# Vector engine's row-maximum pass over the attention scores: a fused add-and-max reduction for one unit of pair 2

A Trainium2 kernel in raw Bass, reviewed for correctness before it was run.

## The reference

~~~python
import numpy as np
import jax
import jax.numpy as jnp
def _softmax(x, axis=-1):
    return jax.nn.softmax(x, axis=axis)
def _gelu(x):
    return jax.nn.gelu(x, approximate=True)
def _silu(x):
    return jax.nn.silu(x)
def _sigmoid(x):
    return jax.nn.sigmoid(x)
def _layernorm(x, axis=-1, eps=1e-05):
    m = jnp.mean(x, axis=axis, keepdims=True)
    v = jnp.var(x, axis=axis, keepdims=True)
    return (x - m) / jnp.sqrt(v + eps)
def _scatter_add(tgt, idx, src, axis=0):
    return tgt.at[idx].add(src)
def _segment_sum(src, seg, n):
    return jax.ops.segment_sum(src, seg, n)
kernel_name = 'mk_prb_d1_jaxref_r4_6e888b'
def setup_inputs(seed: int=0):
    np.random.seed(seed)
    _w = jnp.asarray
    def _L0_attn_setup():
        import jax, jax.numpy as jnp
        import numpy as np
        D_MODEL = 256
        N_HEADS = 16
        HEAD_DIM = D_MODEL // N_HEADS
        BATCH = 2
        SEQ = 512
        def _alibi_bias(seq_len, n_heads, dtype):
            slopes = 1.0 / 2.0 ** (jnp.arange(n_heads, dtype=dtype) / n_heads)
            rel = jnp.arange(seq_len, dtype=dtype)[None, :] - jnp.arange(seq_len, dtype=dtype)[:, None]
            return slopes[:, None, None] * rel[None, :, :]
        key = jax.random.key(seed)
        ks = jax.random.split(key, 9)
        s = 0.02
        return {'x': jax.random.normal(ks[0], (BATCH, SEQ, D_MODEL), dtype=jnp.float32), 'Wq': jax.random.normal(ks[1], (D_MODEL, D_MODEL), dtype=jnp.float32) * s, 'bq': jnp.zeros((D_MODEL,), dtype=jnp.float32), 'Wk': jax.random.normal(ks[2], (D_MODEL, D_MODEL), dtype=jnp.float32) * s, 'bk': jnp.zeros((D_MODEL,), dtype=jnp.float32), 'Wv': jax.random.normal(ks[3], (D_MODEL, D_MODEL), dtype=jnp.float32) * s, 'bv': jnp.zeros((D_MODEL,), dtype=jnp.float32), 'Wo': jax.random.normal(ks[4], (D_MODEL, D_MODEL), dtype=jnp.float32) * s, 'bo': jnpp_zeros() if False else jnp.zeros((D_MODEL,), dtype=jnp.float32)}
    _L0_attn_in = _L0_attn_setup()
    def _L0_ffn_setup():
        import jax, jax.numpy as jnp
        import numpy as np
        B, T, C = (4, 512, 256)
        E = 8
        K = 2
        H = 352
        HS = 352 * 2
        key = jax.random.key(seed)
        k = jax.random.split(key, 8)
        s = 0.02
        return {'x': jax.random.normal(k[0], (B, T, C), jnp.float32), 'Wg': jax.random.normal(k[1], (C, E), jnp.float32) * s, 'W1': jax.random.normal(k[2], (E, C, H), jnp.float32) * s, 'W2': jax.random.normal(k[3], (E, C, H), jnp.float32) * s, 'W3': jax.random.normal(k[4], (E, H, C), jnp.float32) * s, 'Ws1': jax.random.normal(k[5], (C, HS), jnp.float32) * s, 'Ws2': jax.random.normal(k[6], (C, HS), jnp.float32) * s, 'Ws3': jax.random.normal(k[7], (HS, C), jnp.float32) * s}
    _L0_ffn_in = _L0_ffn_setup()
    _d = {'L0_attn_x': _L0_attn_in['x'], 'L0_attn_Wq': _L0_attn_in['Wq'], 'L0_attn_bq': _L0_attn_in['bq'], 'L0_attn_Wk': _L0_attn_in['Wk'], 'L0_attn_bk': _L0_attn_in['bk'], 'L0_attn_Wv': _L0_attn_in['Wv'], 'L0_attn_bv': _L0_attn_in['bv'], 'L0_attn_Wo': _L0_attn_in['Wo'], 'L0_attn_bo': _L0_attn_in['bo'], 'L0_ffn_Wg': _L0_ffn_in['Wg'], 'L0_ffn_W1': _L0_ffn_in['W1'], 'L0_ffn_W2': _L0_ffn_in['W2'], 'L0_ffn_W3': _L0_ffn_in['W3'], 'L0_ffn_Ws1': _L0_ffn_in['Ws1'], 'L0_ffn_Ws2': _L0_ffn_in['Ws2'], 'L0_ffn_Ws3': _L0_ffn_in['Ws3']}
    _x0 = _d['L0_attn_x']
    _d['L0_attn_x'] = jax.random.normal(jax.random.fold_in(jax.random.key(seed), 1), (8, 1024, 256), dtype=_x0.dtype)
    del _x0
    return _d
def reference(L0_attn_x, L0_attn_Wq, L0_attn_bq, L0_attn_Wk, L0_attn_bk, L0_attn_Wv, L0_attn_bv, L0_attn_Wo, L0_attn_bo, L0_ffn_Wg, L0_ffn_W1, L0_ffn_W2, L0_ffn_W3, L0_ffn_Ws1, L0_ffn_Ws2, L0_ffn_Ws3):
    def _L0_attn_ref(x, Wq, bq, Wk, bk, Wv, bv, Wo, bo):
        import jax, jax.numpy as jnp
        import numpy as np
        D_MODEL = 256
        N_HEADS = 16
        HEAD_DIM = D_MODEL // N_HEADS
        BATCH = 2
        SEQ = 512
        def _alibi_bias(seq_len, n_heads, dtype):
            slopes = 1.0 / 2.0 ** (jnp.arange(n_heads, dtype=dtype) / n_heads)
            rel = jnp.arange(seq_len, dtype=dtype)[None, :] - jnp.arange(seq_len, dtype=dtype)[:, None]
            return slopes[:, None, None] * rel[None, :, :]
        B, S, D = x.shape
        H, Hd = (N_HEADS, HEAD_DIM)
        scale = Hd ** (-0.5)
        Q = (x @ Wq + bq).reshape(B, S, H, Hd)
        K = (x @ Wk + bk).reshape(B, S, H, Hd)
        V = (x @ Wv + bv).reshape(B, S, H, Hd)
        scores = jnp.einsum('bqhd,bkhd->bhqk', Q, K) * scale
        scores = scores + _alibi_bias(S, H, x.dtype)[None]
        attn = jax.nn.softmax(scores, axis=-1)
        out = jnp.einsum('bhqk,bkhd->bqhd', attn, V).reshape(B, S, D)
        return out @ Wo + bo
    def _L0_ffn_ref(x, Wg, W1, W2, W3, Ws1, Ws2, Ws3):
        import jax, jax.numpy as jnp
        import numpy as np
        B, T, C = (4, 512, 256)
        E = 8
        K = 2
        H = 352
        HS = 352 * 2
        b, t, c = x.shape
        xf = x.reshape(-1, c)
        n = xf.shape[0]
        router = xf @ Wg
        top_logits, idx = jax.lax.top_k(router, K)
        probs = jax.nn.softmax(top_logits.astype(jnp.float32), axis=-1).astype(x.dtype)
        w = jnp.zeros((n, E), x.dtype).at[jnp.arange(n)[:, None], idx].add(probs)
        h = jax.nn.silu(jnp.einsum('tc,ech->eth', xf, W1)) * jnp.einsum('tc,ech->eth', xf, W2)
        y = jnp.einsum('eth,ehc,te->tc', h, W3, w)
        y = y.reshape(b, t, c)
        hs = jax.nn.silu(xf @ Ws1) * (xf @ Ws2)
        y = y + (hs @ Ws3).reshape(b, t, c)
        return y
    x = L0_attn_x
    xn = _layernorm(x, axis=-1)
    x = x + _L0_attn_ref(xn, L0_attn_Wq, L0_attn_bq, L0_attn_Wk, L0_attn_bk, L0_attn_Wv, L0_attn_bv, L0_attn_Wo, L0_attn_bo) + _L0_ffn_ref(xn, L0_ffn_Wg, L0_ffn_W1, L0_ffn_W2, L0_ffn_W3, L0_ffn_Ws1, L0_ffn_Ws2, L0_ffn_Ws3)
    return x
_drawn_inputs = setup_inputs
def setup_inputs(seed=0):
    import zlib
    import numpy as np
    out = dict(_drawn_inputs(seed))
    spreads = {'L0_attn_bq': (0.0, 2.0),
     'L0_attn_bk': (0.0, 2.0),
     'L0_attn_bv': (0.0, 0.392),
     'L0_attn_bo': (0.0, 0.1)}
    factors = {'L0_attn_Wq': 8.0,
     'L0_attn_Wk': 8.0,
     'L0_ffn_Wg': 4.662,
     'L0_ffn_W1': 4.072,
     'L0_ffn_W2': 4.033,
     'L0_ffn_W3': 4.029,
     'L0_ffn_Ws1': 3.24,
     'L0_ffn_Ws2': 3.211,
     'L0_ffn_Ws3': 3.213}
    for name, (base, spread) in spreads.items():
        noise = np.random.default_rng([zlib.crc32(name.encode()), seed]).standard_normal(out[name].shape)
        drawn = base * np.exp(spread * noise) if base else spread * noise
        out[name] = jnp.asarray(drawn.astype(out[name].dtype))
    for name, factor in factors.items():
        out[name] = (out[name] * factor).astype(out[name].dtype)
    return out
~~~

## The kernel before

This version passed the check below.

Parts that the change does not touch are left out, as marked.

~~~python
from contextlib import ExitStack
import numpy as np
import concourse.bass as bass
from concourse import mybir
F32 = mybir.dt.float32
F32R = mybir.dt.float32r
I32 = mybir.dt.int32
ALU = mybir.AluOpType
ACT = mybir.ActivationFunctionType
AX = mybir.AxisListType
P = 128
NB, S, D = 8, 1024, 256
N = NB * S
NH, HD = 16, 16
NE, HE = 8, 352
HC = ((0, 128), (128, 128), (256, 96))
GT = 512
NG = N // GT
NT = N // P
BT = 256
NBLK = (2 * N - NE) // BT + NE
NSLOT = NBLK * BT
NCMP = N // BT
NPAIR = NB * NH // 2
NUP = 3 * NBLK
RAW = 4 * HE + 3 * D
W2_AT, W3_AT = 2 * HE, 4 * HE
PIECES = ((0, W2_AT), (W2_AT, W3_AT), (W3_AT, RAW))
SX = 2 * D
SHARED = (((0, SX), (SX, 2 * SX), (2 * SX, 3 * SX)), ((0, SX), (SX, 2 * SX), (2 * SX, 3 * SX)),
          ((0, 4 * P), (4 * P, 6 * P), (6 * P, 10 * P)))
SHARED_LOADS = (3, 3, 7)
SCALE = float(HD) ** -0.5
EPS = 1e-5
AHEAD = 64
FIRST = 5
PAIR_AT = (2, 6, 11, 13)
V_AT = 10
NPAD = 8
UNITS = (0, 2, 5, 7)
CUTS = (0, 352, 672, 2 * 512)
ORDER = "SuSuSuPSuSuSuPSuSuP"
ORDER0 = "SuuSuuSuuPSuSuuSuPSuuSuP"
DOUBLE = (2, 6, 10, 14)
KMAX, KEXP = 52, 54
NPT = 8
SCAT_AT = 26
SEMS = (
    "c_ident c_bor c_wq c_wk c_wv c_w c_ali c_one c_pad c_r x0 x1 x2 x3 xn0 xn1 xn2 qh0 qh1 ql0 ql1 vs0 vs1 op0 op1 op2 op3 md0 md1 mx0 mx1 "
    "vst asd sdw asb ox0 ox1 zero wd xg0 xg1 sc0 sc1 wb0 wb1 wb2 xs0 xs1 xs2 xs3 yr0 yr1 xr0 xr1 oro ga0 ga1 ga2 ga3 res "
    "xt qkmm vmm mxmm smm pv rtmm sct gmm up down sdn "
    "wsplh woh xh qkh vev exp acc1 rte wsh sch sg hh yev och "
    "wspll bq wol st ag ve norm xl qkl mxred m16 mtr rcp rt rtm rtd rtw rts rtp rtc wslv scl hf hl ocl s1 gf fin "
    "nhalf rstd lgc vad pad vcp ones zmem mng mnh mnl nrm wslp xb ya"
).split()
# ... lines 56 to 62 left out
class Order:
    def run(self):
# ... lines 65 to 81 left out
        for g in range(NG):
# ... lines 83 to 91 left out
            for o in range(8):
                if o < 4:
                    self.project_qk(g, o)
                else:
                    self.project_v(g, o - 4)
                if o == 4 and g == 0:
# ... lines 98 to 191 left out
    def attention(self, s, n):
        r, kc = divmod(s, 8)
        if s % 2 == 0:
            i = v = 0
            for c in ORDER if r else ORDER0:
                if c == "S":
                    if r < NPAIR:
                        self.scores(r, kc + i // 4, i // 2 % 2, i % 2)
                    i += 1
                elif c == "u":
                    if n < 32 * NPAIR:
                        self.max_unit(n)
                        n += 1
                else:
                    if v == 1 and kc == (0 if r else 4) and r + 1 < NPAIR:
                        self.max_rows(r + 1)
                    if s >= 2:
# ... lines 209 to 261 left out
    def begin_heads(self): pass
    def scores(self, r, kc, hh, half): pass
    def values(self, r, kc, v): pass
    def heads(self, r, i): pass
# ... lines 266 to 285 left out
class Ring(Order):
# ... lines 287 to 289 left out
    def max_unit(self, n, bank=None):
        if bank is None:
            self.turns.append(("max", n))
    def route(self, i):
        if i == 15:
# ... lines 295 to 301 left out
def pieces(b):
    return PIECES if b < NBLK else SHARED[b - NBLK]
def loads(b):
    return 16 * (b // 3 + 1) if b < NBLK else 16 * (b // 3 + SHARED_LOADS[b - NBLK])
def build(nc, t, out):
    ctx = ExitStack()
    with ctx:
        sem = {n: ctx.enter_context(nc.semaphore("s_" + n)) for n in SEMS}
        def sbuf(stack, name, shape, dt=F32):
            return stack.enter_context(nc.sbuf_tensor(name, shape, dt))
        def dram(name, shape):
            return nc.dram_tensor(name, shape, F32).ap()
        ps = ctx.enter_context(nc.psum_tensor("ps", [P, 8, 512], F32))
# ... lines 315 to 341 left out
        vst = sbuf(ctx, "vst", [P, 4, D])
        mx = sbuf(ctx, "mx", [P, 2, 2, 8, 2])
        m16 = sbuf(ctx, "m16", [P, 2, 2, 8])
        mneg = sbuf(ctx, "mneg", [P, 2, 2, 2, 8])
        mT = sbuf(ctx, "mT", [P, 2, 32])
        xr = sbuf(ctx, "xr", [P, 2, 4, D])
        OPS = sbuf(ctx, "OPS", [P, 12 * S], F32R)
        QO = OPS[:, 0:4 * S].rearrange("p (k n) -> p k n", k=4)
        KO = OPS[:, 4 * S:8 * S].rearrange("p (k n) -> p k n", k=4)
        VB = sbuf(ctx, "VB", [P, 8 * S])
        vb = VB[:, :].rearrange("p (b c n) -> p b c n", b=2, c=8)
        A = ExitStack()
# ... lines 354 to 366 left out
        XH, XL = (sbuf(A, n, [P, 2, 2, GT], F32R) for n in ("XH", "XL"))
# ... lines 368 to 371 left out
        B = ExitStack()
# ... lines 373 to 375 left out
        accs = sbuf(B, "accs", [P, 2, GT])
        asum = sbuf(B, "asum", [P, GT])
        sq = sbuf(B, "sq", [P, HD])
        mone = sbuf(B, "mone", [P, HD])
# ... lines 380 to 393 left out
        C = ExitStack()
        OH, OL = (sbuf(C, n, [P, 2, GT], F32R) for n in ("OH", "OL"))
        sbuf(C, "sparec", [P, 2048])
        WR = [sbuf(C, f"WR{i}c", [P, RAW]) for i in range(3)]
        WB = [sbuf(C, "WB0c", [P, 2 * RAW], F32R)]
# ... lines 399 to 401 left out
        CH = OPS[:, 8192:10240].rearrange("p (b c n) -> p b c n", b=2, c=2)
        CL = OPS[:, 10240:12288].rearrange("p (b c n) -> p b c n", b=2, c=2)
        HH = OPS[:, 0:4096].rearrange("p (s n) -> p s n", s=8)
        HL = OPS[:, 4096:8192].rearrange("p (s n) -> p s n", s=8)
# ... lines 406 to 413 left out
        def pt(n):
            s = n % NPT
            return pta[:, s, :] if s < NPT // 2 else ptb[:, s - NPT // 2, :]
        def xslot(b):
            return xr[:, b // 2 % 2, 2 * (b % 2):2 * (b % 2) + 2, :]
# ... lines 419 to 437 left out
        class Tensor(Order):
# ... lines 439 to 463 left out
            def project_bank(self, i):
                g, o = divmod(i - 3, 8)
                if i >= 3 and o < 4:
                    self.w.wait_ge("qkh", 4 * g + o + 1)
                    self.w.wait_ge("qkl", 4 * g + o + 1)
                elif i >= 3:
                    self.w.wait_ge("vev", 4 * g + o - 3)
# ... lines 471 to 485 left out
            def ring_bank(self, what, i):
                at = ring.turns.index((what, i))
                if at >= 4:
                    was, j = ring.turns[at - 4]
                    if was == "max":
                        self.w.wait_ge("mxred", j + 1)
                    else:
                        self.w.wait_ge("rtc", j + 1)
                else:
                    self.w.wait_ge("vev", 4 * NG)
                    if at == 3:
                        self.w.wait_ge("mxred", ring.turns[0][1])
                return 4 + at % 4
            def max_unit(self, n, bank=None):
                r, u = divmod(n, 32)
                hh, i, half = 1 - u // 2 % 2, u // 4, u % 2
                k, h0 = r % 4, 64 * hh
                self.w.wait_ge(f"op{k}", 256 * (r // 4 + 1))
                if bank is None:
                    bank = self.ring_bank("max", n)
                else:
                    self.w.wait_ge("mxred", n)
                self.mm(ps[:, bank, :], QO[h0:h0 + KMAX, k, i * P:(i + 1) * P],
                        KO[h0:h0 + KMAX, k, half * GT:(half + 1) * GT], True, True).then_inc(sem["mxmm"], 1)
            def scores(self, r, kc, hh, half):
                k, h0, n = r % 4, 64 * hh, 32 * r + 4 * kc + 2 * hh + half
                self.w.wait_ge(f"op{k}", 256 * (r // 4 + 1))
                self.w.wait_ge(f"mx{r % 2}", 32 * (r // 2 + 1))
                if n < 3:
                    self.w.wait_ge("xh", NG)
# ... lines 516 to 519 left out
            def values(self, r, kc, v):
                b, j = divmod(r, NH // 2)
                for c in range(kc, kc + 2):
                    at = slice(max(CUTS[v] - GT * (c - kc), 0), min(CUTS[v + 1] - GT * (c - kc), GT))
                    if at.start >= at.stop:
                        continue
# ... lines 526 to 528 left out
                    if c == 0:
                        self.w.wait_ge("acc1", r)
                        self.w.wait_ge("xh", NG)
                        self.w.wait_ge("xl", NG)
                    for hh in range(2):
                        for half in range(2):
                            g4 = 2 * hh + half
                            done = self.mm(ps[32 * g4:32 * g4 + 32, 3, at],
                                           vb[:, b % 2, c, 32 * (2 * j + hh):32 * (2 * j + hh) + 32],
                                           pt(n + hh)[:, half * GT:(half + 1) * GT][:, at], c == 0 and v == 0,
                                           c == 7 and v == 2)
                    if at.stop == GT:
# ... lines 541 to 566 left out
            def block_up(self, b, hc):
# ... lines 568 to 575 left out
                if n < 4:
                    self.w.wait_ge("exp", 32 * NPAIR)
                    self.w.wait_ge("acc1", NPAIR)
                    self.w.wait_ge("mxred", 32 * NPAIR)
                self.w.wait_ge("hf", n - 3)
                self.mm3(ps[0:hn, bank, 0:BT], self.operands(xh, xl, wt, h0, hn))
                self.mm3(ps[0:hn, bank, BT:2 * BT], self.operands(xh, xl, wt, W2_AT + h0, hn)).then_inc(sem["up"], 1)
            def block_down(self, b):
                bank, wt = 6 + b % 2, WB[b % 3]
                self.w.wait_ge("wslv", 2 * b + 2)
                if b < 2:
                    self.w.wait_ge("mxred", 32 * NPAIR)
                self.w.wait_ge("yev", b - 1)
                for j in range(2):
                    ks = []
                    for hc in range(3):
                        n, hn, a = 3 * b + hc, HC[hc][1], W3_AT + hc * D
                        self.w.wait_ge("hh", n + 1)
                        self.w.wait_ge("hl", n + 1)
                        ks.append((HH[0:hn, n % 8, j * P:(j + 1) * P], HL[0:hn, n % 8, j * P:(j + 1) * P],
# ... lines 596 to 609 left out
            def shared_up(self, g, j):
# ... lines 611 to 613 left out
                xh, xl = CH[:, k, :, :], CL[:, k, :, :]
                at, up_at, step = ((j % 2) * P, SX + (j % 2) * P, D) if j < 4 else ((j - 4) * 4 * P, 2 * P, P)
                self.w.wait_ge("sch", NBLK + g + 1)
                self.w.wait_ge("scl", NBLK + g + 1)
# ... lines 618 to 624 left out
                if j == 5:
                    gate.then_inc(sem["up"], 1)
                else:
                    gate.then_inc(sem["gmm"], 1)
                    self.w.wait_ge("hf", n - 1)
# ... lines 630 to 633 left out
            def shared_down(self, g):
# ... lines 635 to 644 left out
                for j in range(4):
                    col = slice(j * P, (j + 1) * P)
                    ks = []
                    for i in range(5):
                        n, wt = up_index(g, i), WB[(NBLK + i // 2) % 3]
                        a = 2 * SX + (i % 2) * D if i < 4 else 6 * P
                        self.w.wait_ge("hh", n + 1)
                        self.w.wait_ge("hl", n + 1)
                        ks.append((HH[:, n % 8, col], HL[:, n % 8, col], wt[:, a:a + D], wt[:, RAW + a:RAW + a + D]))
                    out_j = ps[:, 6 + j // 2, (j % 2) * D:(j % 2) * D + D]
                    self.mm3(out_j, ks, False, False)
                    n, wt, a = up_index(g, 5), WB[(NBLK + 2) % 3], 8 * P
                    self.w.wait_ge("hh", n + 1)
                    self.w.wait_ge("hl", n + 1)
                    self.mm(out_j, HH[:, n % 8, col], wt[:, RAW + a:RAW + a + D], False, False)
                    self.mm(out_j, HH[:, n % 8, col], wt[:, a:a + D], False, j % 2 == 1).then_inc(sem["sdn"], 1)
        class Scalar(Order):
# ... lines 662 to 694 left out
            def project_v(self, g, j):
# ... lines 696 to 698 left out
                self.e.copy(vs[:, k, j, :], ps[:, bank, 0:D + NE]).then_inc(sem["vev"], 1)
            def scores(self, r, kc, hh, half):
                m, n = 16 * r + 2 * kc + hh, 32 * r + 4 * kc + 2 * hh + half
                if m % NPT >= NPT // 2:
                    projections_over(self.w)
# ... lines 704 to 732 left out
            def block_up(self, b, hc):
# ... lines 734 to 741 left out
                self.w.wait_ge("hf", n + 1)
                self.e.copy(HH[0:hn, s, 0:BT], hfq[0:hn, k, :]).then_inc(sem["hh"], 1)
            def block_down(self, b):
                k, bank = b % 2, 6 + b % 2
# ... lines 746 to 748 left out
            def group_columns(self, g):
                b = NBLK + g
                self.w.wait_ge("up", NUP + 6 * (g - 1) if g > 1 else 3 * (b - 1))
                self.w.wait_ge("sct", b + 1)
                self.e.copy(CH[:, b % 2, :, :], ps[:, 0:2, :]).then_inc(sem["sch"], 1)
            def o_columns(self, g):
                self.w.wait_ge("sdn", 4 * g)
                self.w.wait_ge("oro", 32 * (g + 1))
                self.e.copy(OH[:, :, :], orow[:, :, :]).then_inc(sem["och"], 1)
            def shared_up(self, g, j):
                n = up_index(g, j)
                s, k, bank = n % 8, n % 2, 2 + 2 * (n % 2)
                self.w.wait_ge("hf", max(n - 1, NUP))
                if j < 5:
                    self.w.wait_ge("gmm", 5 * g + j + 1)
                    self.e.activation(sg[:, k, :], ps[:, bank, :], ACT.Silu).then_inc(sem["sg"], 1)
                else:
                    self.w.wait_ge("up", n + 1)
                    self.e.activation(sg[64:P, k, :], ps[0:64, bank, :], ACT.Silu).then_inc(sem["sg"], 1)
                if n - 8 >= NUP:
                    self.w.wait_ge("sdn", 4 * ((n - 8 - NUP) // 6 + 1))
                else:
                    self.w.wait_ge("down", (n - 8) // 3 + 1)
                self.w.wait_ge("hf", n + 1)
                if j < 5:
                    self.e.copy(HH[:, s, :], hf[:, k, :]).then_inc(sem["hh"], 1)
                else:
                    self.e.copy(HH[64:P, s, :], hf[64:P, k, :]).then_inc(sem["hh"], 1)
        class Vector(Order):
            def __init__(self, e):
                self.e, self.w = e, Turn(e, sem)
                self.routing = self.route_tokens()
            def stats(self, g, half):
                e, k = self.e, g % 2
                self.w.wait_ge(f"x{g % 4}", 16 * (g // 4 + 1))
                for j in (2 * half, 2 * half + 1):
                    q = e.bn_stats(stats[:, k, j, :], xt[:, g % 4, j, :])
                q.then_inc(sem["st"], 1)
                if half:
                    self.w.wait_ge("st", 2 * g + 2)
                    for j in range(4):
                        q = e.bn_aggr(mv[:, k, j, :], stats[:, k, j, :])
                    q.then_inc(sem["ag"], 1)
                    self.w.wait_ge("ag", g + 1)
                    e.tensor_scalar(veps[:, k, :], mv[:, k, :, 1], EPS, None, ALU.add).then_inc(sem["ve"], 1)
            def split_weights(self):
                e = self.e
                self.w.wait_ge("wsplh", 1)
                e.scalar_tensor_tensor(Wqk["l"][:, 0, :, :], Wst[:, 0, :, :], SCALE, Wqk["h"][:, 0, :, :].bitcast(F32),
                                       ALU.mult, ALU.subtract).then_inc(sem["wspll"], 1)
                self.w.wait_ge("wsplh", 2)
                e.tensor_tensor(Wqk["l"][:, 1, :, :], Wst[:, 1, :, :], Wqk["h"][:, 1, :, :].bitcast(F32),
                                ALU.subtract).then_inc(sem["wspll"], 1)
                self.w.wait_ge("wsplh", 3)
                e.tensor_tensor(Wv["l"][:, :, :], Wvst[:, :, :], Wv["h"][:, :, :].bitcast(F32),
                                ALU.subtract).then_inc(sem["wspll"], 1)
            def split_wo(self):
                e = self.e
                self.w.wait_ge("c_w", 64)
                e.tensor_scalar(bqk[:, 0:2], bqk[:, 0:2], SCALE, None, ALU.mult).then_inc(sem["bq"], 1)
                self.w.wait_ge("woh", 1)
                e.tensor_tensor(WoL[:, :, :], Wost, WoH[:, :, :].bitcast(F32), ALU.subtract).then_inc(sem["wol"], 1)
            def norm(self, g, half):
                k, n = g % 2, g % 3
                self.w.wait_ge("rstd", g + 1)
                self.w.wait_ge("xt", g - 2)
                self.w.wait_ge(f"xn{n}", 16 * (g // 3))
                for j in (2 * half, 2 * half + 1):
                    q = self.e.tensor_scalar(xn[:, n, j, :], xt[:, g % 4, j, :], mv[:, k, j, 0:1],
                                             rstd[:, k, j:j + 1], ALU.subtract, ALU.mult)
                q.then_inc(sem["norm"], 1)
            def columns(self, g):
                k, b = g % 2, 2 * (g % 2)
                self.w.wait_ge("vmm", 4 * (g - 1))
                self.w.wait_ge("xh", g + 1)
                self.e.tensor_tensor(XL[:, k, :, :], ps[:, b:b + 2, :], XH[:, k, :, :].bitcast(F32),
                                     ALU.subtract).then_inc(sem["xl"], 1)
            def project_qk(self, g, o):
                k, bank = g % 2, 4 + (8 * g + o) % 3
                self.w.wait_ge("bq", 1)
                self.w.wait_ge(f"ql{k}", 16 * (g // 2))
                self.w.wait_ge("qkh", 4 * g + o + 1)
                self.e.scalar_tensor_tensor(qkL[:, k, o, :], ps[:, bank, :], bqk[:, o:o + 1],
                                            qkH[:, k, o, :].bitcast(F32), ALU.add, ALU.subtract
                                            ).then_inc(sem["qkl"], 1)
            def max_unit(self, n, bank=None):
                r, u = divmod(n, 32)
                hh, i, half = 1 - u // 2 % 2, u // 4, u % 2
                bank = ring.bank("max", n) if bank is None else bank
                if u // 2 not in DOUBLE or r < 3:
                    self.w.wait_ge("mxmm", n + 1)
                    self.e.reduce_max(mx[:, r % 2, hh, i, half:half + 1], ps[:, bank, :], AX.X).then_inc(sem["mxred"], 1)
                elif half:
                    self.w.wait_ge("mxmm", n + 1)
                    self.e.reduce_max(mx[:, r % 2, hh, i, :], ps[:, bank - 1:bank + 1, :], AX.X).then_inc(sem["mxred"], 2)
                if u == 31:
                    self.w.wait_ge("mxred", n + 1)
                    self.w.wait_ge("mnl", r - 1)
                    self.e.tensor_reduce(m16[:, r % 2, :, :], mx[:, r % 2, :, :, :], AX.X, ALU.max).then_inc(sem["m16"], 1)
            def max_rows(self, r):
                self.w.wait_ge("mnl", r + 1)
                self.w.wait_ge(f"md{r % 2}", 16 * (r // 2))
                self.e.transpose(mT[:, r % 2, :], mneg[:, r % 2, :, :, :].rearrange("p h l i -> p (h l i)")
                                 ).then_inc(sem["mtr"], 1)
            def route(self, i):
                next(self.routing, None)
            def chain(self, q):
                q.then_inc(sem["rt"], 1)
                self.done = self.w.seen.get("rt", 0) + 1
                self.w.wait_ge("rt", self.done)
            def first_of(self, best, one_hot, logits):
                e = self.e
                self.chain(e.tensor_reduce(best, logits, AX.X, ALU.max))
                yield
                self.chain(e.tensor_tensor(rt["eq"][:, :, :], logits, over_experts(best), ALU.is_equal))
                yield
                self.chain(e.tensor_tensor(rt["t"][:, :, :], rt["eq"][:, :, :], over_tiles(crow[:, 0:8]), ALU.mult))
                yield
                self.chain(e.tensor_reduce(rs["r"][:, :], rt["t"][:, :, :], AX.X, ALU.max))
                yield
                self.chain(e.tensor_tensor(one_hot, rt["t"][:, :, :], over_experts(rs["r"][:, :]), ALU.is_equal))
            def route_tokens(self):
                e, w, chain = self.e, self.w, self.chain
                projections_over(w)
                w.wait_ge("c_r", 32)
                yield from self.first_of(rs["m1"][:, :], rt["o1"][:, :, :], Lg[:, :, :])
                yield
                chain(e.scalar_tensor_tensor(rt["pa"][:, :, :], rt["o1"][:, :, :], -3.0e38, Lg[:, :, :],
                                             ALU.mult, ALU.add))
                yield
                yield from self.first_of(rs["m2"][:, :], rt["o2"][:, :, :], rt["pa"][:, :, :])
                e.tensor_tensor(rs["s"][:, :], rs["m2"][:, :], rs["m1"][:, :], ALU.subtract).then_inc(sem["rtd"], 1)
                yield
                yield
                e.tensor_tensor(rt["eq"][:, :, :], rt["o1"][:, :, :], rt["o2"][:, :, :], ALU.add
                                ).then_inc(sem["rtm"], 1)
                yield
                w.wait_ge("rte", 1)
                chain(e.tensor_scalar(rs["r"][:, :], rs["s"][:, :], 1.0, None, ALU.add))
                yield
                chain(e.reciprocal(prob[:, 0, :], rs["r"][:, :]))
                yield
                e.tensor_tensor(prob[:, 1, :], rs["s"][:, :], prob[:, 0, :], ALU.mult).then_inc(sem["rtp"], 1)
                b0 = ps[:, ring.bank("count", 0), :].rearrange("p (n e) -> p n e", e=NE)
                b1 = ps[:, ring.bank("count", 1), :].rearrange("p (n e) -> p n e", e=NE)
                w.wait_ge("rtmm", 1)
                e.tensor_copy(rt["rk"][:, :, :], b0).then_inc(sem["rtc"], 1)
                chain(e.tensor_copy(rt["pa"][:, :, :], b1))
                w.wait_ge("rtc", 1)
                e.tensor_tensor(rt["rk"][:, :, :], rt["rk"][:, :, :], b1, ALU.subtract).then_inc(sem["rtc"], 1)
                a, b = rt["pa"], rt["pb"]
                sh = 1
                while sh < NT:
                    chain(e.tensor_copy(b[:, 0:sh, :], a[:, 0:sh, :]))
                    yield
                    chain(e.tensor_tensor(b[:, sh:NT, :], a[:, sh:NT, :], a[:, 0:NT - sh, :], ALU.add))
                    yield
                    a, b = b, a
                    sh *= 2
                total = a[:, NT - 1, :]
                chain(e.tensor_tensor(cmpn[:, :, :], total.rearrange("p (e u) -> p e u", u=1).broadcast_to([P, NE, NCMP]),
                                      crow[:, 8:8 + NCMP].rearrange("p (u j) -> p u j", u=1).broadcast_to([P, NE, NCMP]),
                                      ALU.is_gt))
                yield
                chain(e.tensor_reduce(cnt["nb"][:, :], cmpn[:, :, :], AX.X, ALU.add))
                yield
                ia, ib = cnt["ia"], cnt["ib"]
                chain(e.tensor_copy(cnt["ia"][:, :], cnt["nb"][:, :]))
                yield
                sh = 1
                while sh < NE:
                    chain(e.tensor_copy(ib[:, 0:sh], ia[:, 0:sh]))
                    yield
                    chain(e.tensor_tensor(ib[:, sh:NE], ia[:, sh:NE], ia[:, 0:NE - sh], ALU.add))
                    yield
                    ia, ib = ib, ia
                    sh *= 2
                chain(e.tensor_tensor(cnt["base"][:, :], ia[:, :], cnt["nb"][:, :], ALU.subtract))
                yield
                chain(e.tensor_tensor(
                    cmpb[:, :, :],
                    crow[:, 8 + NCMP:8 + NCMP + NBLK].rearrange("p (b u) -> p b u", u=1).broadcast_to([P, NBLK, NE]),
                    ia[:, :].rearrange("p (u e) -> p u e", u=1).broadcast_to([P, NBLK, NE]), ALU.is_ge))
                yield
                chain(e.tensor_reduce(bex[:, :], cmpb[:, :, :], AX.X, ALU.add))
                yield
                chain(e.tensor_scalar(bex[:, :], bex[:, :], float(NE - 1), float(P), ALU.min, ALU.mult))
                yield
                e.tensor_scalar(widx[:, :], bex[:, :], crow[:, 8 + NCMP + NBLK:9 + NCMP + NBLK], None, ALU.add
                                ).then_inc(sem["rtw"], 1)
                w.wait_ge("rtc", 2)
                chain(e.tensor_tensor(b[:, :, :], a[:, :, :], rt["rk"][:, :, :], ALU.add))
                yield
                chain(e.scalar_tensor_tensor(b[:, :, :], over_tiles(cnt["base"][:, :]), float(BT), b[:, :, :],
                                             ALU.mult, ALU.add))
                yield
                for i, one_hot in enumerate((rt["o1"], rt["o2"])):
                    best = rs["m1"] if i == 0 else rs["m2"]
                    chain(e.tensor_tensor(rt["t"][:, :, :], b[:, :, :], one_hot[:, :, :], ALU.mult))
                    yield
                    chain(e.tensor_reduce(best[:, :], rt["t"][:, :, :], AX.X, ALU.add))
                    yield
                    e.tensor_copy(slot[:, i, :], best[:, :]).then_inc(sem["rts"], 1)
# ... lines 952 to 971 left out
            def block_up(self, b, hc):
                e = self.e
                hn, n = HC[hc][1], 3 * b + hc
                s, k, bank = n % 8, n % 4, 2 + n % 4
                self.w.wait_ge("hh", n - 3)
                self.w.wait_ge("hl", n - 3)
                self.w.wait_ge("sg", n + 1)
                e.tensor_tensor(hfq[0:hn, k, :], ps[0:hn, bank, BT:2 * BT], sgq[0:hn, k, :], ALU.mult
                                ).then_inc(sem["hf"], 1)
                if b or hc:
                    self.split_block(b + 1, hc)
                self.w.wait_ge("hh", n + 1)
                e.tensor_tensor(HL[0:hn, s, 0:BT], hfq[0:hn, k, :], HH[0:hn, s, 0:BT].bitcast(F32),
                                ALU.subtract).then_inc(sem["hl"], 1)
            def group_columns(self, g):
                b = NBLK + g
                self.w.wait_ge("up", NUP + 6 * (g - 1) if g > 1 else 3 * (b - 1))
                self.w.wait_ge("sch", b + 1)
                self.e.tensor_tensor(CL[:, b % 2, :, :], ps[:, 0:2, :], CH[:, b % 2, :, :].bitcast(F32),
# ... lines 991 to 996 left out
            def shared_up(self, g, j):
                e = self.e
                n = up_index(g, j)
                s, k = n % 8, n % 2
                self.w.wait_ge("hh", max(n - 1, NUP))
                self.w.wait_ge("hl", max(n - 1, NUP))
                self.w.wait_ge("up", n + 1)
                self.w.wait_ge("sg", n + 1)
                if j < 5:
                    e.tensor_tensor(hf[:, k, :], ps[:, 3 + 2 * (n % 2), :], sg[:, k, :], ALU.mult).then_inc(sem["hf"], 1)
                    self.w.wait_ge("hh", n + 1)
                    e.tensor_tensor(HL[:, s, :], hf[:, k, :], HH[:, s, :].bitcast(F32), ALU.subtract).then_inc(sem["hl"], 1)
                else:
                    e.tensor_tensor(hf[64:P, k, :], ps[64:P, 2 + 2 * (n % 2), :], sg[64:P, k, :], ALU.mult
                                    ).then_inc(sem["hf"], 1)
                    self.w.wait_ge("hh", n + 1)
                    e.tensor_tensor(HH[0:64, s, :], hf[64:P, k, :], HH[64:P, s, :].bitcast(F32), ALU.subtract
                                    ).then_inc(sem["hl"], 1)
            def shared_down(self, g):
# ... lines 1016 to 1018 left out
                for j in range(4):
# ... lines 1020 to 1022 left out
                    e.scalar_tensor_tensor(yr[:, k, j, :], gath[:, j, 0, :], prob[:, 0, i:i + 1],
                                           ps[:, 6 + j // 2, (j % 2) * D:(j % 2) * D + D], ALU.mult, ALU.add
                                           ).then_inc(sem["s1"], 1)
                    if j:
                        self.second(g, j - 1)
                self.second(g, 3)
                if g == NG - 1:
                    self.w.wait_ge("xb", g + 1)
                    for j in range(4):
                        self.w.wait_ge("gf", 4 * g + j + 1)
                        e.tensor_tensor(yr[:, k, j, :], yr[:, k, j, :], xres[:, j, :], ALU.add).then_inc(sem["fin"], 1)
            def second(self, g, j):
                i, k = 4 * g + j, g % 2
                self.w.wait_ge("s1", i + 1)
                self.e.scalar_tensor_tensor(yr[:, k, j, :], gath[:, j, 1, :], prob[:, 1, i:i + 1], yr[:, k, j, :],
                                            ALU.mult, ALU.add).then_inc(sem["gf"], 1)
        class Pool(Order):
            def __init__(self, e):
# ... lines 1041 to 1064 left out
            def finish_v(self, g):
# ... lines 1066 to 1070 left out
                e.tensor_tensor(vs[:, k, :, 0:D], vs[:, k, :, 0:D],
                                bvr[:, :].rearrange("p (u d) -> p u d", u=1).broadcast_to([P, 4, D]), ALU.add
                                ).then_inc(sem["vad"], 1)
            def load_v(self, b, f):
# ... lines 1075 to 1106 left out
            def heads(self, r, i):
# ... lines 1108 to 1113 left out
                self.w.wait_ge("asb", 16 * (r + 1))
                self.e.tensor_tensor(accs[:, r % 2, :], accs[:, r % 2, :], asum[:, :], ALU.mult
                                     ).then_inc(sem["nrm"], 1)
            def pack_expert(self, x):
# ... lines 1118 to 1148 left out
            def gather_weights(self, b):
                k = b % 3
                if b < NBLK:
# ... lines 1152 to 1155 left out
                    self.e.indirect_dma_start(WR[k][:, :], None, Wd[:, :],
                                              bass.IndirectOffsetOnAxis(ap=widx[:, b:b + 1], axis=0)
                                              ).then_inc(sem[f"wb{k}"], 16)
                else:
                    self.w.wait_ge("wslp", b - 2)
                    self.w.wait_ge("wslv", 2 * (b - 2))
                    w1, w2, w3, x, done = t["Ws1"], t["Ws2"], t["Ws3"], b - NBLK, sem[f"wb{k}"]
                    parts = ((0, 2 * D, D, w1), (SX, 2 * D, D, w2)) if x < 2 else (
                        (0, 2 * P, P, w1), (2 * P, 2 * P, P, w2), (4 * P, 2 * P, 64, w1), (4 * P + 64, 2 * P, 64, w2))
                    for i, (at, size, width, w) in enumerate(parts):
                        c0 = x * D if i < 2 else 5 * P
                        lo = at if i < 2 else 4 * P
                        self.e.dma_start(WR[k][:, lo:lo + size].rearrange("p (c n) -> p c n", c=2)
                                         [:, :, at - lo:at - lo + width], rows(w[:, c0:c0 + width])).then_inc(done, 16)
                    if x < 2:
                        self.e.dma_start(WR[k][:, 2 * SX:3 * SX].rearrange("p (c n) -> p c n", c=2),
                                         rows(w3[x * D:(x + 1) * D, :])).then_inc(done, 16)
                    else:
                        self.e.dma_start(WR[k][:, 6 * P:8 * P], w3[4 * P:5 * P, :]).then_inc(done, 16)
                        for i in range(2):
# ... lines 1176 to 1200 left out
            def shared_down(self, g):
# ... lines 1202 to 1205 left out
                e.tensor_tensor(xres, xres, bor[:, :].rearrange("p (u d) -> p u d", u=1).broadcast_to([P, 4, D]),
                                ALU.add).then_inc(sem["xb"], 1)
                if g < NG - 1:
                    self.w.wait_ge("gf", 4 * g + 4)
                    self.w.wait_ge("xb", g + 1)
                    e.tensor_tensor(yr[:, k, :, :], yr[:, k, :, :], xres, ALU.add).then_inc(sem["ya"], 1)
        class Sync(Order):
            def __init__(self, e):
# ... lines 1214 to 1239 left out
            def store_qk(self, g):
# ... lines 1241 to 1243 left out
                self.e.dma_start(QKh.rearrange("(o p) n -> p o n", p=P)[:, :, at], qkH[:, k, :, :].bitcast(F32)
                                 ).then_inc(sem[f"qh{k}"], 16)
                self.w.wait_ge("qkl", 4 * g + 4)
                self.e.dma_start(QKl.rearrange("(o p) n -> p o n", p=P)[:, :, at], qkL[:, k, :, :].bitcast(F32)
                                 ).then_inc(sem[f"ql{k}"], 16)
# ... lines 1249 to 1252 left out
            def load_pair(self, r, i):
# ... lines 1254 to 1264 left out
                dst, o, parts, al = ((QO, 0, (QKh, QKl, QKh), 1), (KO, D, (QKh, QKh, QKl), 0))[i // 2]
                for n in (0, 1) if i % 2 == 0 else (2,):
                    for h in range(2):
                        h0 = o + 32 * j + HD * h
# ... lines 1269 to 1274 left out
            def max_rows(self, r):
                self.w.wait_ge("mtr", r + 1)
                self.w.wait_ge(f"mx{r % 2}", 32 * (r // 2))
                self.e.dma_start(Md[r % 2].rearrange("(c b n) -> b c n", c=32, b=4), mT[:, r % 2, :]
                                 ).then_inc(sem[f"md{r % 2}"], 16)
            def place_rows(self, r):
                self.w.wait_ge(f"md{r % 2}", 16 * (r // 2 + 1))
                for hh in range(2):
                    self.e.dma_start(QO[64 * hh + 52:64 * hh + 54, r % 4, :].bitcast(F32),
                                     Md[r % 2, 16 * P * hh:16 * P * (hh + 1)].rearrange("(l n) -> l n", l=2)
                                     ).then_inc(sem[f"mx{r % 2}"], 16)
            def heads(self, r, i):
                e = self.e
# ... lines 1288 to 1296 left out
                elif i == 2:
                    self.w.wait_ge("nrm", r)
                    self.w.wait_ge("sdw", 16 * (r + 1))
                    e.dma_start(asum[:, :], Sd[k].rearrange("(q u n) -> q u n", q=4, u=1).broadcast_to([4, 32, GT])
                                ).then_inc(sem["asb"], 16)
                else:
                    self.w.wait_ge("nrm", r + 1)
                    e.dma_start(OTd[r], accs[:, k, :]).then_inc(sem[f"ox{k}"], 16)
# ... lines 1305 to 1314 left out
            def load_rows(self, g):
                k = (NBLK + g) % 2
                self.w.wait_ge("sct", NBLK + g - 1 if g >= 2 else NBLK)
                self.e.dma_start(xr[:, k, :, :], xn_v[g]).then_inc(sem[f"xr{k}"], 16)
            def load_o(self, g):
# ... lines 1320 to 1328 left out
            def shared_down(self, g):
                k = g % 2
                if g < NG - 1:
                    self.w.wait_ge("ya", g + 1)
                    self.e.dma_start(out_v[g], yr[:, k, :, :]).then_inc(sem[f"yr{k}"], 16)
                else:
                    for j in range(4):
                        self.w.wait_ge("fin", j + 1)
# ... lines 1337 to 1356 left out
def constants():
# ... lines 1358 to 1364 left out
    row = np.tile(row[None, :], (P, 1))
    row[:, -1] = np.arange(P)
    return {"c_ident": np.eye(P, dtype=np.float32), "c_one": np.ones((4, 4 * S), np.float32), "c_alibi": alibi, "c_tri": tri, "c_row": row}
_NAMES = {"L0_attn_x": "x", "L0_attn_Wq": "Wq", "L0_attn_bq": "bq", "L0_attn_Wk": "Wk", "L0_attn_bk": "bk",
# ... lines 1369 to 1371 left out
def kernel(**inputs):
# ... lines 1373 to 1378 left out
    for short, a in named.items():
        arrays[f"in_{short}"] = a
        t[short] = nc.dram_tensor(f"in_{short}", a.shape, mybir.dt.from_np(a.dtype), kind="ExternalInput").ap()
    out = nc.dram_tensor("out_0", (NB, S, D), F32, kind="ExternalOutput").ap()
# ... lines 1383 to 1386 left out
~~~

## The change

For one row-maximum unit, the Vector engine takes the maximum through `tensor_tensor_reduce` instead of `reduce_max`. The score bank is combined with the attention-phase buffer `asum`, the elementwise result goes back into `asum`, and the maximum goes to the usual column of `mx`. A wait on `qkl` places the new use of `asum` after the last projected low-part tile. Every other unit and the `mxred` count stay as they were.

~~~diff
--- before.py
+++ after.py
@@ -836,9 +836,13 @@
                 hh, i, half = 1 - u // 2 % 2, u // 4, u % 2
                 bank = ring.bank("max", n) if bank is None else bank
                 if u // 2 not in DOUBLE or r < 3:
                     self.w.wait_ge("mxmm", n + 1)
-                    self.e.reduce_max(mx[:, r % 2, hh, i, half:half + 1], ps[:, bank, :], AX.X).then_inc(sem["mxred"], 1)
+                    if n == 80:
+                        self.w.wait_ge("qkl", 64)
+                        self.e.tensor_tensor_reduce(asum[:, :], ps[:, bank, :], asum[:, :], 1.0, -3.0e38, ALU.add, ALU.max, mx[:, r % 2, hh, i, half:half + 1]).then_inc(sem["mxred"], 1)
+                    else:
+                        self.e.reduce_max(mx[:, r % 2, hh, i, half:half + 1], ps[:, bank, :], AX.X).then_inc(sem["mxred"], 1)
                 elif half:
                     self.w.wait_ge("mxmm", n + 1)
                     self.e.reduce_max(mx[:, r % 2, hh, i, :], ps[:, bank - 1:bank + 1, :], AX.X).then_inc(sem["mxred"], 2)
                 if u == 31:
~~~

## The check

The check is the build for the chip, then a run in the instruction-level simulator with its race detector on. The run must end, and the outputs must be finite and agree with the reference within bounds. The ways it can end:

A. it passes
B. a data race: two accesses to the same memory (SBUF, PSUM or DRAM) that nothing orders, a PSUM bank conflict among them
C. a semaphore race: a wait that different increments can meet, or an increment or clear that is not ordered with a wait and can change what the wait sees
D. deadlock or hang: instructions wait on each other for ever, whether the build finds the cycle, the simulator stops, or the run times out
E. NaN or inf turns up in an output or on the way
F. wrong values: finite, but they differ from the reference by more than the check allows
G. a read of memory that was never written or still holds another tile's data, or an access out of bounds
H. the build refuses the kernel: no space, an operand or instruction that the hardware rules do not allow, or a check of the builder such as low-precision accumulation
I. the chip stops the program with an error

## The review, before the run

**Which unit it is.** `n == 80` gives r = 2, u = 16, hh = 1, i = 4, half = 0. Since r < 3, the single-bank branch is taken. `UNITS` has four entries, which over groups 5 to 15 suggests 44 units issued during the projections. `ORDER0` holds 13 `u` per even step, so s = 0 covers 44–56, s = 2 covers 57–69 and s = 4 covers 70–82. Unit 80 is the eleventh `u` of s = 4, after that step's second `P`, while pair 0 is still being scored.

**Semaphore counts.** `qkl` gains 4 per group over 16 groups, which is 64, all earlier in Vector's own program. `wait_ge("qkl", 64)` is therefore reachable and has a single producer. The new instruction adds 1 to `mxred`, as the old one did. The ring reuse `wait_ge("mxred", j + 1)` and the u == 31 reduction see unchanged totals, so no deadlock or semaphore race shows.

**PSUM.** The bank is the same and still ordered by `wait_ge("mxmm", n + 1)`. There is one PSUM input and one SBUF input, which fits the limit in the Trainium skill's "PSUM — Partial Sum Buffer" page. Both inputs are fp32 [128, 512] starting at partition 0.

**Instruction form.** The operands read as out, in0, in1, scale 1.0, initial −3e38, add, max, accumulator. The shapes agree. The builder's signature is not shown, so a small build risk remains.

**Races on the `asum` bytes, earlier side.** `asum` is allocated in stack `B`. `projections_over` and the named stacks imply that `B` reuses the space of projection stack `A`. The last accesses there could be DMA stores of `qkH`, `qkL`, `xn` or `vs`, and `qkl` only proves Vector's own writes.

A longer chain closes this:
- Scalar calls `projections_over(self.w)` once `m % NPT >= 4`, that is from kc = 2.
- Tensor's scores and values at s = 4 depend on those exponentials.
- Matmul 80 follows them in Tensor's order, and Vector waits for `mxmm` 81.

One hidden link is the body of `projections_over`. The Vector page "VectorE: DVE Perf Modes" requires a semaphore for a same-engine read after write, and the `qkl` wait supplies one if the bytes were `qkL`.

**Races, later side.** The first regular write of `asum` is Sync's DMA in `heads(r, 2)`, after `wait_ge("sdw", 16 * (r + 1))`. For pair 0 that follows its reciprocals, which Pool signals with `rcp`. Vector waits `mxred` 96 at n = 95 and then raises `m16`, which Pool waits for before that `rcp`, so unit 80 is ordered ahead of the DMA. Pool's `accs * asum` follows `asb`, so the scratch result never reaches an output.

**Contents of `asum` at unit 80.** This is the least trusted place. In the shown code the only writer of `asum` is that DMA: `e.dma_start(asum[:, :], Sd[k]...)`. For pair 0 it needs the pair's finished sums, after kc = 7. Unit 80 runs around kc = 4 of pair 0, so nothing has written `asum` yet.

The in1 operand `asum[:, :]` therefore reads bytes that the tensor never received. They are either leftovers of a projection buffer or never-written memory. The `qkl` wait orders this read after the old owner's writes but does not initialise `asum`. No `memset` precedes it.

**Numerics if the read were allowed.** The row maximum is only the softmax shift. Finite leftovers of a few units move it slightly, and the normalisation cancels that. Small residuals would be invisible, so wrong values are unlikely. Never-written bytes would give NaN in the elementwise result. The forecast turns on whether the simulator refuses a stale read through a newly allocated tensor. If it does not, the version could pass.

**Found safe:** the index into `mx`, the `DOUBLE` branch (inactive for r < 3), in-place elementwise use of `asum`, and the order of `m16` after `mxred`.

Chances: A 24%, B 10%, C 1%, D 1%, E 6%, F 5%, G 48%, H 5%, I 0%.

Forecast: G

## The result

The version read memory that it had not written, or went out of bounds.

~~~text
RuntimeError: Attempt to read data for sbuf tensor asum (id: 48) accessed memory that's potentially conflicting with
  - XL (line 311, 
~~~

## The repair

A later version passed the same check. Against the failing version:

~~~diff
--- before.py
+++ after.py
@@ -831,21 +831,21 @@
                 self.e.scalar_tensor_tensor(qkL[:, k, o, :], ps[:, bank, :], bqk[:, o:o + 1],
                                             qkH[:, k, o, :].bitcast(F32), ALU.add, ALU.subtract
                                             ).then_inc(sem["qkl"], 1)
             def max_unit(self, n, bank=None):
                 r, u = divmod(n, 32)
                 hh, i, half = 1 - u // 2 % 2, u // 4, u % 2
                 bank = ring.bank("max", n) if bank is None else bank
                 if u // 2 not in DOUBLE or r < 3:
                     self.w.wait_ge("mxmm", n + 1)
-                    if n == 80:
+                    if n == 400:
                         self.w.wait_ge("qkl", 64)
-                        self.e.tensor_tensor_reduce(asum[:, :], ps[:, bank, :], asum[:, :], 1.0, -3.0e38, ALU.add, ALU.max, mx[:, r % 2, hh, i, half:half + 1]).then_inc(sem["mxred"], 1)
+                        self.e.tensor_tensor_reduce(VB[:, 0:512], ps[:, bank, :], VB[:, 512:1024], 1.0, -3.0e38, ALU.add, ALU.max, mx[:, r % 2, hh, i, half:half + 1]).then_inc(sem["mxred"], 1)
                     else:
                         self.e.reduce_max(mx[:, r % 2, hh, i, half:half + 1], ps[:, bank, :], AX.X).then_inc(sem["mxred"], 1)
                 elif half:
                     self.w.wait_ge("mxmm", n + 1)
                     self.e.reduce_max(mx[:, r % 2, hh, i, :], ps[:, bank - 1:bank + 1, :], AX.X).then_inc(sem["mxred"], 2)
                 if u == 31:
                     self.w.wait_ge("mxred", n + 1)
                     self.w.wait_ge("mnl", r - 1)
                     self.e.tensor_reduce(m16[:, r % 2, :, :], mx[:, r % 2, :, :, :], AX.X, ALU.max).then_inc(sem["m16"], 1)
~~~

## Why

**The fault.** The added instruction uses `asum[:, :]` as its second input: `tensor_tensor_reduce(asum[:, :], ps[:, bank, :], asum[:, :], 1.0, -3.0e38, ...)`. At that moment nothing has yet been written through `asum`.

`asum` is allocated in the later scope, `asum = sbuf(B, "asum", [P, GT])`. `XL` is allocated in the earlier scope, `XH, XL = (sbuf(A, n, [P, 2, 2, GT], F32R) ...`. The tool says that the `asum` read touches memory potentially conflicting with `XL`, so the two share SBUF bytes. "line 311" is the return line of the `sbuf` helper, through which both tensors are allocated; it does not locate the access.

**Order of events.**
1. `columns(g)` writes `XL` on Vector during the projections.
2. Unit `n == 80` is r = 2, u = 16, which takes the single-bank branch. If 44 units are issued during the projections (inferred from `UNITS` and `FIRST`; the call is in lines left out), the 13 `u` of `ORDER0` per even step put unit 80 in step s = 4 of pair 0.
3. The only other writer of `asum` in the code shown is Sync's `e.dma_start(asum[:, :], Sd[k]...)`. It waits for `sdw`, which needs pair 0's finished sums, so it comes after key chunk 7.

The read at 2 therefore comes before the first write at 3, and some of its bytes still count as `XL`'s.

**Why the added wait does not help.** `wait_ge("qkl", 64)` is met by 4 increments in each of 16 groups, made by Vector itself. It orders the read after the `qkL` writes. It puts no data into `asum`.

**The repair.** The change of operands removes the fault. The input becomes `VB[:, 512:1024]` and the elementwise output `VB[:, 0:512]`. `VB` is allocated in `ctx`, outside the phase scopes. These columns are chunks 1 and 0 of `vb` slot 0, which the `values` matmuls of batch 0 read, so they have been filled through `VB` itself.

The move to `n == 400` belongs with that change. At unit 80, pairs 1 to 7 of batch 0 still need chunk 0 of slot 0, and the new output would overwrite it. On the same count, 96 units are issued by the end of pair 0 and 32 in each later pair until the units run out. Unit 400 then falls in pair 10, where `b % 2` is 1 and `values` reads the other slot. It is again u = 16, outside `DOUBLE`. The kept `qkl` wait has no part in the cure.

This cures the stale read; it does not merely hide it. It does not give back a true row maximum, since `mx` receives the maximum of scores plus unrelated V data. That value only serves as the softmax shift, which the normalisation cancels, and the repaired version passed. Going back to plain `reduce_max` for every unit is the earlier version, which also passed.

**Not settled.** The message is cut off after `XL`, so other overlapping tensors may have been listed. The bodies of `load_v` and `projections_over` are left out; that slot 0 is not reloaded at a harmful time rests on the passing run. Keeping `asum` with a Vector memset before the read was not run.

## On a chip

Probably little harm: on the code, where the bytes are `XL`'s the read would return what `XL` left there, the small residual `ps - XH`, and this would only nudge a softmax shift that normalisation cancels. The result would then depend on how the allocator happened to place the tensors. This rests on the code and the tool's naming of `XL`; no chip run is shown.

## The review in hindsight

The review forecast G and gave the right cause. The deciding step was to look for the first writer of the operand: "In the shown code the only writer of `asum` is that DMA". It then placed that DMA after pair 0's sums and unit 80 near kc = 4 of pair 0. It also saw that the `qkl` wait "orders this read after the old owner's writes but does not initialise `asum`".

There is one gap. For the last accesses to the earlier owner's bytes it offered "DMA stores of `qkH`, `qkL`, `xn` or `vs`", and the part of the message shown names `XL`. `XL` is visible in scope `A`, in the line `XH, XL = (sbuf(A, n, ...`. `columns` writes it on Vector, and the write is signalled by `xl`. The remark that the `qkl` wait would supply the read-after-write order "if the bytes were `qkL`" was conditional, and the part of the message shown does not name `qkL`. Listing every tensor allocated in scope `A`, with its own semaphore, would have included it. The forecast did not depend on this.

## What to carry to other kernels

When a change borrows an existing buffer as an input, find the first instruction that writes it through its own name and check that it covers the bytes read and that its completion is ordered before the new read. A semaphore wait orders the read against other accesses; it does not fill the buffer. If the buffer's scope takes over space from an earlier phase, the bytes may still be another tensor's, as `XL`'s were here. If it is a long-lived buffer instead, check which later readers still need the part that the change overwrites.
